# Second layer's normalisation split between ScalarE and VectorE, with ReLU applied as the transposed groups leave PSUM and the TensorE schedule regrouped to match

A Trainium2 kernel in raw Bass, reviewed for correctness before it was run.

## The reference

~~~python
import numpy as np
import jax
import jax.numpy as jnp
def _softmax(x, axis=-1):
    return jax.nn.softmax(x, axis=axis)
def _gelu(x):
    return jax.nn.gelu(x, approximate=True)
def _silu(x):
    return jax.nn.silu(x)
def _sigmoid(x):
    return jax.nn.sigmoid(x)
def _layernorm(x, axis=-1, eps=1e-05):
    m = jnp.mean(x, axis=axis, keepdims=True)
    v = jnp.var(x, axis=axis, keepdims=True)
    return (x - m) / jnp.sqrt(v + eps)
def _scatter_add(tgt, idx, src, axis=0):
    return tgt.at[idx].add(src)
def _segment_sum(src, seg, n):
    return jax.ops.segment_sum(src, seg, n)
kernel_name = 'mk_adj_preln_d2_adj_r2_2d683a'
def setup_inputs(seed: int=0):
    np.random.seed(seed)
    _w = jnp.asarray
    def _rec_inputs():
        import jax
        import jax.numpy as jnp
        _gk = jax.random.key(seed)
        x = -0.000929 + 1 * jax.random.normal(jax.random.fold_in(_gk, 1), (4096, 128), jnp.float32)
        _a = jax.random.bernoulli(jax.random.fold_in(_gk, 2), 0.00390625, (4096, 4096))
        adj = _a.astype(jnp.int32)
        return (x, adj)
    x, adj = _rec_inputs()
    def _L0_gnn_setup():
        import jax
        import jax.numpy as jnp
        import numpy as np
        from jax import lax
        N = 4096
        F = 128
        CHUNK = 64
        key = jax.random.key(seed)
        kx, ka = jax.random.split(key)
        X = jax.random.normal(kx, (N, F), dtype=jnp.float32)
        adj = jax.random.randint(ka, (N, N), 0, 2, dtype=jnp.int32)
        return {'X': X, 'adj': adj}
    _L0_gnn_all = _L0_gnn_setup()
    _L0_gnn_in = {k: v for k, v in _L0_gnn_all.items() if k in ()}
    del _L0_gnn_all
    def _L1_gnn_setup():
        import jax, jax.numpy as jnp
        import numpy as np
        NEG_INF = -9000000000000000.0
        ALPHA = 0.2
        key = jax.random.key(seed)
        k1, k2, k3, k4 = jax.random.split(key, 4)
        N, F_IN, H, D = (4096, 128, 4, 32)
        h = jax.random.normal(k1, (N, F_IN), dtype=jnp.float32)
        adj = jax.random.randint(k2, (N, N), 0, 2, dtype=jnp.int32)
        W = jax.random.normal(k3, (F_IN, H * D), dtype=jnp.float32) * (1.0 / np.sqrt(F_IN))
        a = jax.random.normal(k4, (1, H, 2 * D), dtype=jnp.float32)
        return {'h': h, 'adj': adj, 'W': W, 'a': a}
    _L1_gnn_all = _L1_gnn_setup()
    _L1_gnn_in = {k: v for k, v in _L1_gnn_all.items() if k in ('W', 'a')}
    del _L1_gnn_all
    return {'x': x, 'adj': adj, 'L1_gnn_W': _L1_gnn_in['W'], 'L1_gnn_a': _L1_gnn_in['a']}
def reference(x, adj, L1_gnn_W, L1_gnn_a):
    import jax
    import jax.numpy as jnp
    def _L0_gnn_ref(X, adj):
        import jax
        import jax.numpy as jnp
        import numpy as np
        from jax import lax
        N = 4096
        F = 128
        CHUNK = 64
        neg = jnp.finfo(X.dtype).min
        mask = adj != 0
        n, f = X.shape
        def body(_, mrows):
            vals = jnp.max(jnp.where(mrows[:, :, None], X[None, :, :], neg), axis=1)
            has_nbr = jnp.any(mrows, axis=1)
            return (None, jnp.where(has_nbr[:, None], vals, jnp.zeros((), X.dtype)))
        _, out = lax.scan(body, None, mask.reshape(n // CHUNK, CHUNK, n))
        return out.reshape(n, f)
    def _L1_gnn_ref(h, adj, W, a):
        import jax, jax.numpy as jnp
        import numpy as np
        NEG_INF = -9000000000000000.0
        ALPHA = 0.2
        N = h.shape[0]
        H = a.shape[1]
        D = a.shape[2] // 2
        Wh = (h @ W).reshape(N, H, D)
        a_src = a[0, :, :D]
        a_dst = a[0, :, D:]
        s_src = jnp.einsum('nhd,hd->nh', Wh, a_src)
        s_dst = jnp.einsum('nhd,hd->nh', Wh, a_dst)
        e = s_src[:, None, :] + s_dst[None, :, :]
        e = jnp.where(e >= 0, e, ALPHA * e)
        e = jnp.where(adj[:, :, None] > 0, e, NEG_INF)
        attention = jax.nn.softmax(e, axis=1)
        h_prime = jnp.einsum('ijh,jhd->ihd', attention, Wh)
        return jax.nn.elu(h_prime.reshape(N, H * D))
    h = jnp.maximum(_layernorm(x, axis=-1), 0.0)
    x = x + _L0_gnn_ref(h, adj)
    h = jnp.maximum(_layernorm(x, axis=-1), 0.0)
    x = x + _L1_gnn_ref(h, adj, L1_gnn_W, L1_gnn_a)
    return x
_drawn_inputs = setup_inputs
def setup_inputs(seed=0):
    import zlib
    import numpy as np
    out = dict(_drawn_inputs(seed))
    spreads = {}
    factors = {}
    for name, (base, spread) in spreads.items():
        noise = np.random.default_rng([zlib.crc32(name.encode()), seed]).standard_normal(out[name].shape)
        drawn = base * np.exp(spread * noise) if base else spread * noise
        out[name] = jnp.asarray(drawn.astype(out[name].dtype))
    for name, factor in factors.items():
        out[name] = (out[name] * factor).astype(out[name].dtype)
    return out
~~~

## The kernel before

This version passed the check below.

Parts that the change does not touch are left out, as marked.

~~~python
import numpy as np
import concourse.bass as bass
from concourse import mybir
from contextlib import ExitStack
F32 = mybir.dt.float32
BF16 = mybir.dt.bfloat16
F16 = mybir.dt.float16
I32 = mybir.dt.int32
ALU = mybir.AluOpType
ACT = mybir.ActivationFunctionType
AX = mybir.AxisListType
P = 128
WIN = 4
DIAG = 256.0
SCALE = 4096.0
EPS = 1e-5
ALPHA = 0.2
NEG_INF = 9000000000000000.0
SPREAD = 60.0
LARGEST = 1e6
def hold(engine, semaphore, value, passed):
    engine.wait_ge(semaphore, value)
    engine.sem_inc(passed, 1)
def emit(nc, x_dram, adj_dram, w_dram, a_dram, out_dram):
    N, F = x_dram.shape
    H, D2 = a_dram.shape[1], a_dram.shape[2]
    D = D2 // 2
    NC = N // P
    GW = 512
    NG = N // GW
    GB = GW // P
    E = F + 2 * H
# ... lines 33 to 36 left out
    mask_dram = nc.dram_tensor("mask_t_dram", (N, N), BF16, kind="Internal").ap()
# ... lines 38 to 40 left out
    s_dram = nc.dram_tensor("s_dram", (H, N), F32, kind="Internal").ap()
    ctx = ExitStack()
    def sem(name):
        return ctx.enter_context(nc.semaphore(name))
    with ctx:
        def sb(name, shape, dt, where=ctx):
            return where.enter_context(nc.sbuf_tensor(name, shape, dt))
        banks = [ctx.enter_context(nc.psum_tensor(f"bank{i}", [P, 512], F32)) for i in range(8)]
# ... lines 49 to 59 left out
        def statistics(vec, link, blocks, sqrt_in_ready, sqrt_done, count):
# ... lines 61 to 66 left out
            link(last)
            nc.vector.tensor_scalar(rstd[:, r], mv[:, r, 1], EPS, None, ALU.add).then_inc(sqrt_in_ready, 1)
            link(nc.vector.tensor_scalar(vareps[:, r], mv[:, r, 1], EPS, -0.5, ALU.add, ALU.mult))
            vec.wait_ge(sqrt_done, count)
# ... lines 71 to 82 left out
        with first:
# ... lines 84 to 91 left out
            with scope:
# ... lines 93 to 133 left out
                NU = NG * NC // WIN
                NV = NU // 2
                STEPS = WIN * NU
# ... lines 137 to 141 left out
                LATE = NG + 2
                FREE = NG
# ... lines 144 to 165 left out
                MORE = 2 ** NG
                with nc.Block() as block:
                    @block.sync
                    def _(sp):
# ... lines 170 to 180 left out
                        def count(w, s, q):
# ... lines 182 to 188 left out
                            else:
                                sp.wait_ge(stat, 9 * w + 3)
                                sp.dma_start(maxrow[:], rowmax[:]).then_inc(maxrow_in, 16)
                        sp.dma_start(xs[:, 0:WIN, :], x_view[:, 0:WIN, :]).then_inc(x_in, 16)
                        sp.dma_start(adjs[0][:], adj_tiles(0, 0)).then_inc(adj_in[0], 16)
                        sp.dma_start(xs[:, WIN:NC, :], x_view[:, WIN:NC, :]).then_inc(x_rest_in, 16)
                        sp.dma_start(adjs[1][:], adj_tiles(0, 1)).then_inc(adj_in[1], 16)
                        sp.dma_start(w_ext[:, 0:F], w_dram).then_inc(w_in, 16)
                        sp.wait_ge(a_zero, 1)
                        for k in range(2):
# ... lines 199 to 207 left out
                    def _(act):
                        def convert(v, s, q):
# ... lines 210 to 212 left out
                            wait(act, turned, n - WIN + 1)
                            nc.scalar.copy(adj16[q][:], adjs[s][:, :, q * P:(q + 1) * P]).then_inc(adj16_ready, 1)
                        def mask_out_of_psum(v, s, q):
                            n = WIN * (2 * v + s) + q
                            if q == 0:
                                wait(act, mask_out[s], 16 * v)
                            act.wait_ge(turned, n + 1)
                            nc.scalar.copy(mask_t[s][:, q, :], turn_ps[q % 2]).then_inc(mask_ready, 1)
                        def code_out_of_psum(v, s, q):
                            n = WIN * (2 * v + s) + q
                            wait(act, pick_ready, 2 * (n - 1))
                            wait(act, rest_ready, n - 1)
                            act.wait_ge(coded, n + 1)
                            nc.scalar.copy(code[q % 2][:], code_ps[:]).then_inc(code_ready, 1)
                        def rest_code_out_of_psum(v, s, q):
                            u = 2 * v + s
# ... lines 229 to 232 left out
                            dst = rest_code[:, slot, q, :] if isinstance(slot, int) else \
                                rest_code[:, bass.ds(slot, 1), q, :].rearrange("p o i -> p (o i)")
                            nc.scalar.copy(dst, rest_code_ps[:]).then_inc(rest_code_ready, 1)
                        def later(fn, v, s, q, by):
                            k = WIN * s + q + by
                            if not (isinstance(v, int) and v == NV - 1 and k >= 2 * WIN):
                                fn(v + k // (2 * WIN), k // WIN % 2, k % WIN)
                        def pair(v, between):
                            for s in range(2):
                                for q in range(WIN):
# ... lines 243 to 245 left out
                                    rest_code_out_of_psum(v, s, q)
                        def sqrt(k, blocks):
                            act.wait_ge(var_ready, k + 1)
                            nc.scalar.activation(rstd[:, blocks], rstd[:, blocks], ACT.Sqrt).then_inc(sqrt_done, 1)
                        sqrt(0, slice(0, WIN))
                        for q in range(3):
# ... lines 252 to 258 left out
                    def _(pe):
# ... lines 260 to 275 left out
                        def make_code(v, s, q):
                            n = WIN * (2 * v + s) + q
                            pe.wait_ge(mask_ready, n + 1)
                            wait(pe, code_ready, n)
                            nc.tensor.matmul(code_ps[:], rank_w[:], mask_t[s][:, q, :], start=True, stop=True).then_inc(coded, 1)
                        def make_rest_code(v, s, q):
                            n = WIN * (2 * v + s) + q
# ... lines 283 to 287 left out
                            nc.tensor.matmul(rest_code_ps[:], rank_w[:], rest[q][:], start=(q == 0), stop=True,
                                             skip_group_check=True).then_inc(rest_coded, 1)
                        def near(v, s, q, r):
                            u = 2 * v + s
# ... lines 292 to 376 left out
                    def _(pool):
# ... lines 378 to 387 left out
                        def chunk_steps(c, seen):
# ... lines 389 to 398 left out
                            yield lambda: nc.gpsimd.tensor_tensor(flat(hparts[:, c, 1, :]), hc[:], flat(hparts[:, c, 0, :]),
                                                                  ALU.subtract).then_inc(h_ready, 1)
                        def pair(v, between):
                            end = isinstance(v, int) and v > 0
                            steps = [] if end else list(chunk_steps(WIN + v, 4 * v))
                            for s in range(2):
                                for q in range(WIN):
# ... lines 406 to 409 left out
                                    if k < len(steps):
                                        steps[k]()
                        nc.gpsimd.memset(ident[:], 0.0).then_inc(const_built, 1)
                        nc.gpsimd.memset(rank_w[:], 1.0).then_inc(const_built, 1)
                        pool.wait_ge(const_built, 2)
                        nc.gpsimd.affine_select(out=ident[:], in_=ident[:], compare_op=ALU.not_equal, fill=1.0,
                                                base=0, pattern=[[-1, P]], channel_multiplier=1).then_inc(const_built, 1)
                        nc.gpsimd.affine_select(out=rank_w[:], in_=rank_w[:], compare_op=ALU.is_gt, fill=0.0,
                                                base=0, pattern=[[1, P]], channel_multiplier=-1).then_inc(const_built, 1)
                        pool.wait_ge(const_built, 4)
                        nc.gpsimd.tensor_copy(ident16[:], ident[:]).then_inc(ident_built, 1)
                        nc.gpsimd.affine_select(out=rank_w[:], in_=rank_w[:], compare_op=ALU.not_equal, fill=DIAG,
                                                base=0, pattern=[[1, P]], channel_multiplier=-1).then_inc(rank_built, 1)
# ... lines 423 to 436 left out
                    def _(vec):
# ... lines 438 to 445 left out
                        def leftover_code(t):
                            slot = t % (2 * NG)
                            return rest_code[:, slot, :, :] if isinstance(slot, int) else \
                                rest_code[:, bass.ds(slot, 1), :, :].rearrange("p o q i -> p (o q) i")
                        def bits_value():
# ... lines 451 to 456 left out
                        def max_leftover(t):
                            before = vec.snap(n_over)
                            hold(vec, over_gathered, before + 1, vec_passed)
                            view = at(acc, t % NG, GW)
                            nc.vector.tensor_tensor(view, near_ps[0][:], view, ALU.max).then_inc(over_maxed, 1)
                            vec.reg_add(n_over, n_over, 1)
# ... lines 463 to 488 left out
                        def rest_picks(u, q):
# ... lines 490 to 492 left out
                            slot = u % (2 * NG)
                            src = rest_code[:, slot, q, :] if isinstance(slot, int) else \
                                rest_code[:, bass.ds(slot, 1), q, :].rearrange("p o i -> p (o i)")
                            for r in range(2):
                                nc.vector.tensor_scalar(rest_pick[q % 2][r][:], src, DIAG + r, None, ALU.is_equal
                                                        ).then_inc(rest_pick_ready, 1)
                        def near_max(u, q, r):
                            n = WIN * u + q
                            wait(vec, maxed, 2 * n + r)
                            vec.wait_ge(gathered, 2 * n + r + 1)
                            view = at(acc, u % NG, GW)
                            nc.vector.tensor_tensor(view, near_ps[r][:], view, ALU.max).then_inc(maxed, 1)
                        def rest_max(u, after):
                            view = at(acc, u % NG, GW)
                            for r in range(2):
                                wait(vec, rest_maxed, 2 * u + r)
# ... lines 509 to 541 left out
                        def count(w, s, place):
# ... lines 543 to 547 left out
                            if k == 0:
                                vec.wait_ge(last_in, 16 * NG * (w + 1))
                            else:
                                vec.wait_ge(stat, 9 * w + k)
                            if k == 0:
# ... lines 553 to 567 left out
                            elif k == 7:
                                nc.vector.tensor_reduce(top[:, 0:1], needy[:].rearrange("o k g -> o (k g)"), AX.X, ALU.add
                                                        ).then_inc(stat, 1)
                            else:
                                nc.vector.tensor_copy(need[:], top[:, 0:1]).then_inc(stat, 1)
                        def load(w):
                            hold(vec, stat, 9 * (w + 1), vec_passed)
                            vec.reg_mov(bits, vec.value_load(need[0:1, 0:1], min_val=0, max_val=MORE * MORE))
                        link = linker(vec, norm_chain)
                        vec.wait_ge(x_in, 16)
                        window = range(0, WIN)
                        statistics(vec, link, window, var_ready, sqrt_done, 1)
                        link(nc.vector.tensor_tensor(h[:], xs[:, 0:WIN, :], mv[:, 0:WIN, 0:1].to_broadcast([P, WIN, F]),
                                                     ALU.subtract))
                        link(nc.vector.tensor_tensor(h[:], h[:], rstd[:, 0:WIN].unsqueeze(2).to_broadcast([P, WIN, F]),
                                                     ALU.mult))
                        link(nc.vector.tensor_scalar(h[:], h[:], 0.0, SCALE, ALU.max, ALU.mult))
                        link(nc.vector.tensor_copy(hparts[:, 0:WIN, 0, :], h[:]))
                        link(nc.vector.tensor_tensor(hparts[:, 0:WIN, 1, :], h[:], hparts[:, 0:WIN, 0, :], ALU.subtract))
                        vec.sem_inc(h_ready, WIN)
                        for g in range(2 * NG):
                            nc.vector.memset(bit[:, g // NG, g % NG:g % NG + 1], float(2 ** g)).then_inc(bit_set, 1)
                        vec.wait_ge(x_rest_in, 16)
                        statistics(vec, link, range(WIN, NC), var_ready, sqrt_done, 2)
                        vec.sem_inc(rstd_ready, 1)
                        vec.wait_ge(acc_zero, 1)
                        vec.wait_ge(bit_set, 2 * NG)
                        picks(0, 0, 0)
                        walk(vec, pair, lambda w, s, q: count(w, s, q), load)
                        for g in range(NG - 2, NG):
                            pick_leftover(NG * (NG - 2) + g)
                            max_leftovers(NG * (NG - 2) + g)
                        for place in range(WIN * WIN):
                            count(NG - 1, 1, place)
                        load(NG - 1)
                        for g in range(NG):
                            pick_leftover(NG * (NG - 1) + g)
                            max_leftovers(NG * (NG - 1) + g)
                        taken = vec.snap(n_over)
                        hold(vec, over_maxed, taken + 1, vec_passed)
        second = ExitStack()
        with second:
            wh = sb("wh", [P, NC, E], F32, second)
            h2t = acc
            gmax = sb("gmax", [P, 2 * H], F32, second)
            flag = sb("flag", [P, 1], I32, second)
            scope = ExitStack()
            with scope:
                h2 = sb("h2", [P, NC, F], F32, scope)
                mean_rstd = sb("mean_rstd", [P, NC], F32, scope)
                lmax = sb("lmax", [P, 2 * H], F32, scope)
                test = sb("test", [P, 3], F32, scope)
                spread = sb("spread", [P, H], F32, scope)
                x1_ps, x1_done, stats_ready, h2_ready, h2t_ps, h2t_done = (
                    sem("x1_ps"), sem("x1_done"), sem("stats_ready"), sem("h2_ready"), sem("h2t_ps"), sem("h2t_done"))
                vec2, var2_ready, sqrt2_done, wh_ps, wh_by_vec, wh_by_act = (
                    sem("vec2"), sem("var2_ready"), sem("sqrt2_done"), sem("wh_ps"), sem("wh_by_vec"), sem("wh_by_act"))
                lmax_ready, gmax_ready = sem("lmax_ready"), sem("gmax_ready")
                wt_ps, wt_sb, wa_ps, wa_sb = sem("wt_ps"), sem("wt_sb"), sem("wa_ps"), sem("wa_sb")
                NW = NC // 2
                WV = 10
                HB = NC // 2
                HG = NG // 2
                with nc.Block() as block:
                    @block.tensor
                    def _(pe):
                        for g in range(NG):
                            if g >= 4:
                                pe.wait_ge(x1_done, g - 3)
                            for k in range(GB):
                                b = GB * g + k
                                last = nc.tensor.transpose(banks[g % 4][:, k * P:(k + 1) * P], acc[:, b * P:(b + 1) * P],
                                                           ident[:])
                            last.then_inc(x1_ps, 1)
                            if g == 3:
                                pe.wait_ge(w_in, 16)
                                nc.tensor.transpose(banks[4][:, 0:P], w_ext[:, 0:F], ident[:]).then_inc(wt_ps, 1)
                        pe.wait_ge(wt_sb, 1)
                        pe.wait_ge(a_in, 16 * 2 * H)
                        nc.tensor.matmul(banks[5][:, 0:2 * H], wt[:], a_diag[:], start=True, stop=True).then_inc(wa_ps, 1)
                        pe.wait_ge(x1_done, NG)
                        pe.wait_ge(wa_sb, 1)
                        for half in range(2):
                            for g in range(half * HG, (half + 1) * HG):
                                pe.wait_ge(h2_ready, GB * (g + 1))
                                if g >= 4:
                                    pe.wait_ge(h2t_done, g - 3)
                                for k in range(GB):
                                    last = nc.tensor.transpose(banks[4 + g % 4][:, k * P:(k + 1) * P],
                                                               h2[:, GB * g + k, :], ident[:])
                                last.then_inc(h2t_ps, 1)
                            for w in range(half * NW // 2, (half + 1) * NW // 2):
                                pe.wait_ge(h2t_done, (2 * w) // GB + 1)
                                if w >= 4:
                                    if w - 4 < WV:
                                        pe.wait_ge(wh_by_vec, w - 3)
                                    else:
                                        pe.wait_ge(wh_by_act, w - 3 - WV)
                                for k in range(2):
                                    c = 2 * w + k
                                    last = nc.tensor.matmul(banks[w % 4][:, k * E:(k + 1) * E], h2t[:, c * P:(c + 1) * P],
                                                            w_ext[:], start=True, stop=True)
                                last.then_inc(wh_ps, 1)
                    def copy_wh(engine_copy, w):
                        return engine_copy(wh[:, 2 * w:2 * w + 2, :],
                                           banks[w % 4][:, 0:2 * E].rearrange("p (k e) -> p k e", e=E))
                    @block.vector
                    def _(vec):
                        link = linker(vec, vec2)
                        for half in range(2):
                            r = slice(half * HB, (half + 1) * HB)
                            for g in range(half * HG, (half + 1) * HG + 1):
                                if g < (half + 1) * HG:
                                    vec.wait_ge(x1_ps, g + 1)
                                    view = xs[:, GB * g:GB * (g + 1), :]
                                    nc.vector.scalar_tensor_tensor(view, banks[g % 4][:].rearrange("p (b f) -> p b f", f=F),
                                                                   1.0 / SCALE, view, ALU.mult, ALU.add).then_inc(x1_done, 1)
                                if g > half * HG:
                                    vec.wait_ge(x1_done, g)
                                    for b in range(GB * (g - 1), GB * g):
                                        nc.vector.bn_stats(stats[:, b, :], xs[:, b, :]).then_inc(stats_ready, 1)
                            for b in range(half * HB, (half + 1) * HB):
                                vec.wait_ge(stats_ready, b + 1)
                                last = nc.vector.bn_aggr(mv[:, b, :], stats[:, b, :])
                            link(last)
                            nc.vector.tensor_scalar(rstd[:, r], mv[:, r, 1], EPS, None, ALU.add).then_inc(var2_ready, 1)
                            link(nc.vector.tensor_scalar(vareps[:, r], mv[:, r, 1], EPS, -0.5, ALU.add, ALU.mult))
                            vec.wait_ge(sqrt2_done, half + 1)
                            link(nc.vector.reciprocal(rstd[:, r], rstd[:, r]))
                            link(nc.vector.tensor_tensor(vareps[:, r], vareps[:, r], rstd[:, r], ALU.mult))
                            link(nc.vector.tensor_tensor(vareps[:, r], vareps[:, r], rstd[:, r], ALU.mult))
                            link(nc.vector.scalar_tensor_tensor(rstd[:, r], vareps[:, r], 1.5, rstd[:, r], ALU.add, ALU.mult))
                            nc.vector.scalar_tensor_tensor(mean_rstd[:, r], mv[:, r, 0], -1.0, rstd[:, r],
                                                           ALU.mult, ALU.mult).then_inc(var2_ready, 1)
                        for w in range(WV):
                            vec.wait_ge(wh_ps, w + 1)
                            copy_wh(nc.vector.tensor_copy, w).then_inc(wh_by_vec, 1)
                        vec.wait_ge(wh_by_vec, WV)
                        vec.wait_ge(wh_by_act, NW - WV)
                        dst = wh[:, :, F + H:E].rearrange("p c h -> p h c")
                        link(nc.vector.tensor_reduce(lmax[:, 0:H], dst, AX.X, ALU.max))
                        link(nc.vector.tensor_reduce(lmax[:, H:2 * H], dst, AX.X, ALU.min, negate=True))
                        vec.sem_inc(lmax_ready, 1)
                        vec.wait_ge(gmax_ready, 1)
                        link(nc.vector.tensor_tensor(spread[:], gmax[:, 0:H], gmax[:, H:2 * H], ALU.add))
                        link(nc.vector.tensor_reduce(test[:, 0:1], spread[:], AX.X, ALU.max))
                        link(nc.vector.tensor_reduce(test[:, 1:2], gmax[:], AX.X, ALU.max))
                        link(nc.vector.tensor_scalar(test[:, 0:1], test[:, 0:1], SPREAD, None, ALU.is_le))
                        link(nc.vector.tensor_scalar(test[:, 1:2], test[:, 1:2], LARGEST, None, ALU.is_le))
                        link(nc.vector.tensor_tensor(flag[:], test[:, 0:1], test[:, 1:2], ALU.mult))
                    @block.scalar
                    def _(act):
                        act.wait_ge(wt_ps, 1)
                        nc.scalar.copy(wt[:], banks[4][:, 0:P]).then_inc(wt_sb, 1)
                        def sqrt(half):
                            r = slice(half * HB, (half + 1) * HB)
                            act.wait_ge(var2_ready, 2 * half + 1)
                            nc.scalar.activation(rstd[:, r], rstd[:, r], ACT.Sqrt).then_inc(sqrt2_done, 1)
                        sqrt(0)
                        act.wait_ge(wa_ps, 1)
                        nc.scalar.copy(w_ext[:, F:E], banks[5][:, 0:2 * H]).then_inc(wa_sb, 1)
                        for half in range(2):
                            act.wait_ge(var2_ready, 2 * half + 2)
                            def normalise(b):
                                nc.scalar.activation(h2[:, b, :], xs[:, b, :], ACT.Relu, bias=mean_rstd[:, b:b + 1],
                                                     scale=rstd[:, b:b + 1]).then_inc(h2_ready, 1)
                            for g in range(half * HG, (half + 1) * HG + 1):
                                if g < (half + 1) * HG:
                                    for b in range(GB * g, GB * (g + 1)):
                                        normalise(b)
                                if g == 2:
                                    sqrt(1)
                                if g > half * HG:
                                    act.wait_ge(h2t_ps, g)
                                    nc.scalar.copy(h2t[:, (g - 1) * GW:g * GW], banks[4 + (g - 1) % 4][:]).then_inc(h2t_done, 1)
                        for w in range(WV, NW):
                            act.wait_ge(wh_ps, w + 1)
                            copy_wh(nc.scalar.copy, w).then_inc(wh_by_act, 1)
                    @block.gpsimd
                    def _(pool):
                        pool.wait_ge(lmax_ready, 1)
                        nc.gpsimd.partition_all_reduce(gmax[:], lmax[:], P, bass.bass_isa.ReduceOp.max).then_inc(gmax_ready, 1)
            narrow = nc.values_load(flag[0:1, 0:1], min_val=0, max_val=1)
            v = dict(locals())
            with nc.If(narrow == 1):
                factored_attention(nc, sem, sb, banks, v)
            with nc.Else():
                general_attention(nc, sem, sb, banks, v)
def factored_attention(nc, sem, sb, banks, v):
    N, F, H, D, NC, NG, GW, GB, E = (v[k] for k in ("N", "F", "H", "D", "NC", "NG", "GW", "GB", "E"))
    wh, h2t, xs, w_ext, gmax = v["wh"], v["h2t"], v["xs"], v["w_ext"], v["gmax"]
    mask_dram, out_dram = v["mask_dram"], v["out_dram"]
    NP = H // 2
    C1 = D + 1
    C3 = 3 * C1
    CG = 2 * C3
    CM = 2 * C3 + 2
    CV = 4 * C3 + 2
    OB = (0, 3 * C3 + 2)
    OD = (C3, 2 * C3 + 2)
    OG = (0, 2 * C3 + 2)
    PIECE = 8
    NPC = NC // PIECE
    NGB = 8
    BIG = float(2 ** 30)
    out_view = out_dram.rearrange("(b p) f -> p b f", p=P)
    mask_view = mask_dram.rearrange("(c p) i -> p c i", p=P)
    scope = ExitStack()
    with scope:
        vals = sb("vals", [P, NC * NP, CV], BF16, scope)
        ndcol = sb("ndcol", [P, NC, H], F32, scope)
        dbig = sb("dbig", [P, NC, H], F32, scope)
        amul = sb("amul", [P, NC, H], F32, scope)
        cmul = sb("cmul", [P, NC, H], F32, scope)
        mean = sb("mean", [P, F], F32, scope)
        mask = sb("mask", [P, NC, GW], BF16, scope)
        srow = sb("srow", [P, H, GW], F32, scope)
        mask_in = [sem(f"mask_in{i}") for i in range(NPC)]
        srow_in = [sem(f"srow_in{a}") for a in range(NP)]
        s_dram = v["s_dram"]
        def load(sp, g, p):
            sp.dma_start(mask[:, p * PIECE:(p + 1) * PIECE, :],
                         mask_view[:, p * PIECE:(p + 1) * PIECE, bass.ts(g, GW)]).then_inc(mask_in[p], 16)
        def rows(sp, g, a):
            sp.dma_start(srow[:, 2 * a:2 * a + 2, :],
                         s_dram[2 * a:2 * a + 2, bass.ts(g, GW)].partition_broadcast(P)).then_inc(srow_in[a], 16)
        prep = ExitStack()
        with prep:
# ... lines 796 to 805 left out
            full, full_by_pool, high_done, second_ready, mid_done = (
                sem(n) for n in ("full", "full_by_pool", "high_done", "second_ready", "mid_done"))
            s_rows = h2t[0:H, :]
            NQ = 4
            QC = NC // NQ
# ... lines 811 to 825 left out
            with nc.Block() as block:
                @block.sync
                def _(sp):
# ... lines 829 to 833 left out
                    for a in range(NP):
                        rows(sp, 0, a)
                @block.tensor
                def _(pe):
                    for g in range(NG):
                        if g >= 4:
                            pe.wait_ge(s_sb, g - 3)
                        nc.tensor.matmul(banks[4 + g % 4][0:H, :], w_ext[:, F:F + H], h2t[:, g * GW:(g + 1) * GW],
                                         start=True, stop=True).then_inc(s_ps, 1)
                    pe.wait_ge(ones_ready, 1)
                    for c in range(NC):
                        last = nc.tensor.matmul(banks[0][:, 0:F], ones[:], wh[:, c, 0:F], start=(c == 0), stop=(c == NC - 1))
                    last.then_inc(mean_ps, 1)
                @block.gpsimd
# ... lines 848 to 857 left out
                def _(act):
# ... lines 859 to 861 left out
                    for g in range(NG):
                        act.wait_ge(s_ps, g + 1)
                        nc.scalar.copy(s_rows[:, g * GW:(g + 1) * GW], banks[4 + g % 4][0:H, :]).then_inc(s_sb, 1)
                    def high(i, q):
                        if i == 0:
                            act.wait_ge(full, 2 * (q + 1))
                        else:
                            act.wait_ge(full_by_pool, 2 * (q + 1))
                        for k in range(2):
                            src, dst = piece(i, q, k, 0)
                            nc.scalar.copy(dst, src).then_inc(high_done, 1)
                    def middle(i, q, n):
                        for k in range(2):
                            act.wait_ge(second_ready, 2 * n + k + 1)
                            src, dst = piece(i, q, k, 1)
                            nc.scalar.copy(dst, src).then_inc(mid_done, 1)
                    order = [(0, q) for q in range(NQ)] + [(1, q) for q in range(NQ)]
                    for n in range(2 * NQ + 1):
# ... lines 880 to 891 left out
                def _(vec):
# ... lines 893 to 897 left out
                    dmax = gmax[:, 0:H].unsqueeze(1).to_broadcast([P, NC, H])
                    link(nc.vector.tensor_tensor(bexp[:], wh[:, :, F + H:E], dmax, ALU.subtract))
                    link(nc.vector.tensor_scalar(dexp[:], bexp[:], ALPHA, None, ALU.mult))
                    vec.sem_inc(exp_in, 2)
# ... lines 902 to 909 left out
                    link(nc.vector.tensor_tensor(zm[:], z0[:], z5[:], ALU.max))
                    link(nc.vector.tensor_tensor(amul[:], z0[:], zm[:], ALU.subtract))
                    link(nc.vector.tensor_tensor(cmul[:], z5[:], zm[:], ALU.subtract))
                    vec.sem_inc(exp_in, 2)
                    def second(i, q, n):
                        for k in range(2):
                            vec.wait_ge(high_done, 2 * n + k + 1)
                            src, dst = piece(i, q, k, 0)
                            nc.vector.tensor_tensor(src, src, dst, ALU.subtract).then_inc(second_ready, 1)
                    def third(i, q, n):
                        for k in range(2):
                            vec.wait_ge(mid_done, 2 * n + k + 1)
                            src, dst = piece(i, q, k, 1)
                            last = nc.vector.tensor_tensor(piece(i, q, k, 2)[1], src, dst, ALU.subtract)
                        return last
                    order = [(0, q) for q in range(NQ)] + [(1, q) for q in range(NQ)]
# ... lines 926 to 932 left out
                    vec.wait_ge(mean_done, 1)
        step = [sb(f"step{i}", [P, GW], BF16, scope) for i in range(8)]
        hmat = [sb(f"hmat{i}", [P, GW], BF16, scope) for i in range(NGB)]
        own = sb("own", [P, GB, 2 * CG], F32, scope)
        all_ = sb("all", [P, GB, CM], F32, scope)
# ... lines 938 to 951 left out
        U = 2 * NC
# ... lines 953 to 987 left out
        LSUM = 2 * 8 + 1 + 2 * 3
        LPG = 2 * (LSUM + 2) + 4
        by_act = [(c, k) for c in range(NC) for k in range(2) if k == 1 or c % 2 == 1]
        NS = len(by_act)
        assert NS % len(step) == 0
        with nc.Block() as block:
# ... lines 994 to 1038 left out
            def _(act):
                act.sem_inc(cleared, 6)
                def steps(g, s, a, n, first):
# ... lines 1042 to 1044 left out
                    if not first or n >= len(step):
                        before_c, before_k = by_act[n - len(step)]
                        act.wait_ge(hmat_ready, U * s + 2 * before_c + before_k + 1 - (U if n < len(step) else 0))
                    nc.scalar.activation(step[n % len(step)][:], srow[:, 2 * a + k, :], ACT.Relu,
                                         bias=dbig[:, c, 2 * a + k:2 * a + k + 1], scale=BIG).then_inc(step_ready, 1)
                def clear(s):
                    act.wait_ge(fin_free, s + 1)
                    hold(act, swept, s + 1, apass)
                    for b in range(GB):
                        nc.scalar.copy(own[:, b, :], banks[b][:, 0:2 * CG]).then_inc(cleared, 1)
                    for b in range(2):
                        nc.scalar.copy(all_[:, 2 * b:2 * b + 2, :],
# ... lines 1057 to 1117 left out
            def _(pool):
# ... lines 1119 to 1126 left out
                def wait(semaphore, value, static):
                    pool.wait_ge(semaphore, value) if static else hold(pool, semaphore, value, ppass)
                def finish(g, a, s, base, static):
                    link = linked(base, static)
# ... lines 1131 to 1155 left out
def general_attention(nc, sem, sb, banks, v):
    N, F, H, D, NC, NG, GW, GB, E = (v[k] for k in ("N", "F", "H", "D", "NC", "NG", "GW", "GB", "E"))
# ... lines 1158 to 1160 left out
    with scope:
# ... lines 1162 to 1178 left out
        VL = 3 + 6 * H + 3
        with nc.Block() as block:
# ... lines 1181 to 1189 left out
            def _(pe):
                pe.wait_ge(wrep_ready, 1)
                for h in range(H):
                    for g in range(NG):
# ... lines 1194 to 1196 left out
                        nc.tensor.matmul(banks[n % 4][:], wrep[:, h, :], h2t[:, g * GW:(g + 1) * GW],
                                         start=True, stop=True).then_inc(drow_ps, 1)
                pe.wait_ge(drow_done, NG * H)
                with pe.Fori(0, NC) as b:
# ... lines 1201 to 1217 left out
            def _(act):
                for n in range(NG * H):
                    act.wait_ge(drow_ps, n + 1)
                    nc.scalar.copy(drow[:, n // NG, (n % NG) * GW:(n % NG + 1) * GW], banks[n % 4][:]).then_inc(drow_done, 1)
                with act.Fori(0, NC) as b:
                    for h in range(H):
# ... lines 1224 to 1227 left out
                        for g in range(NG):
                            act.wait_ge(p_ps, NG * i + g + 1)
                            if h > 0 and g == 0:
                                act.wait_ge(pv, i)
                            nc.scalar.copy(pt[:, g * GW:(g + 1) * GW], banks[g % 2][:]).then_inc(p_evac, 1)
                    act.wait_ge(s_elu, b + 1)
                    nc.scalar.activation(neg[:], neg[:], ACT.Exp).then_inc(elu_exp, 1)
            @block.vector
            def _(vec):
                nc.vector.tensor_copy(wrep[:], w_ext[:, F + H:E].unsqueeze(2).to_broadcast([P, H, P])).then_inc(wrep_ready, 1)
                vec.wait_ge(drow_done, NG * H)
                vec.sem_inc(arow_free, 1)
# ... lines 1240 to 1273 left out
_INS = ["x", "adj", "L1_gnn_W", "L1_gnn_a"]
def kernel(**inputs):
# ... lines 1276 to 1281 left out
    for name in _INS:
        a = _np.ascontiguousarray(inputs[name])
        arrays[f"in_{name}"] = a
        args.append(nc.dram_tensor(f"in_{name}", a.shape, _mybir.dt.from_np(a.dtype), kind="ExternalInput").ap())
    out = nc.dram_tensor("out_x", inputs["x"].shape, _mybir.dt.float32, kind="ExternalOutput").ap()
# ... lines 1287 to 1290 left out
~~~

## The change

The second layernorm's per-block scale and shift, with its ReLU, ran entirely on ScalarE, which also evacuates every transposed `h2` group. The change gives the second 16 blocks to VectorE as one subtract-and-multiply per block. It moves ReLU into ScalarE's PSUM evacuation, where it costs nothing extra and is harmless for blocks already rectified. TensorE now starts the second half's transposes earlier and interleaves the first half's `wh` matmuls with them, so the three engines overlap better.

~~~diff
--- before.py
+++ after.py
@@ -617,10 +617,11 @@
                 mean_rstd = sb("mean_rstd", [P, NC], F32, scope)
                 lmax = sb("lmax", [P, 2 * H], F32, scope)
                 test = sb("test", [P, 3], F32, scope)
                 spread = sb("spread", [P, H], F32, scope)
-                x1_ps, x1_done, stats_ready, h2_ready, h2t_ps, h2t_done = (
-                    sem("x1_ps"), sem("x1_done"), sem("stats_ready"), sem("h2_ready"), sem("h2t_ps"), sem("h2t_done"))
+                x1_ps, x1_done, stats_ready, h2t_ps, h2t_done = (
+                    sem("x1_ps"), sem("x1_done"), sem("stats_ready"), sem("h2t_ps"), sem("h2t_done"))
+                h2_by_act, h2_by_vec = sem("h2_by_act"), sem("h2_by_vec")
                 vec2, var2_ready, sqrt2_done, wh_ps, wh_by_vec, wh_by_act = (
                     sem("vec2"), sem("var2_ready"), sem("sqrt2_done"), sem("wh_ps"), sem("wh_by_vec"), sem("wh_by_act"))
                 lmax_ready, gmax_ready = sem("lmax_ready"), sem("gmax_ready")
                 wt_ps, wt_sb, wa_ps, wa_sb = sem("wt_ps"), sem("wt_sb"), sem("wa_ps"), sem("wa_sb")
@@ -646,29 +647,39 @@
                         pe.wait_ge(a_in, 16 * 2 * H)
                         nc.tensor.matmul(banks[5][:, 0:2 * H], wt[:], a_diag[:], start=True, stop=True).then_inc(wa_ps, 1)
                         pe.wait_ge(x1_done, NG)
                         pe.wait_ge(wa_sb, 1)
-                        for half in range(2):
-                            for g in range(half * HG, (half + 1) * HG):
-                                pe.wait_ge(h2_ready, GB * (g + 1))
-                                if g >= 4:
-                                    pe.wait_ge(h2t_done, g - 3)
-                                for k in range(GB):
-                                    last = nc.tensor.transpose(banks[4 + g % 4][:, k * P:(k + 1) * P],
-                                                               h2[:, GB * g + k, :], ident[:])
-                                last.then_inc(h2t_ps, 1)
-                            for w in range(half * NW // 2, (half + 1) * NW // 2):
-                                pe.wait_ge(h2t_done, (2 * w) // GB + 1)
-                                if w >= 4:
-                                    if w - 4 < WV:
-                                        pe.wait_ge(wh_by_vec, w - 3)
-                                    else:
-                                        pe.wait_ge(wh_by_act, w - 3 - WV)
-                                for k in range(2):
-                                    c = 2 * w + k
-                                    last = nc.tensor.matmul(banks[w % 4][:, k * E:(k + 1) * E], h2t[:, c * P:(c + 1) * P],
-                                                            w_ext[:], start=True, stop=True)
-                                last.then_inc(wh_ps, 1)
+                        def turn_h2(g):
+                            if g < HG:
+                                pe.wait_ge(h2_by_act, GB * (g + 1))
+                            else:
+                                pe.wait_ge(h2_by_vec, GB * (g + 1 - HG))
+                            if g >= 4:
+                                pe.wait_ge(h2t_done, g - 3)
+                            for k in range(GB):
+                                last = nc.tensor.transpose(banks[4 + g % 4][:, k * P:(k + 1) * P],
+                                                           h2[:, GB * g + k, :], ident[:])
+                            last.then_inc(h2t_ps, 1)
+                        def make_wh(w):
+                            pe.wait_ge(h2t_done, (2 * w) // GB + 1)
+                            if w >= 4:
+                                if w - 4 < WV:
+                                    pe.wait_ge(wh_by_vec, w - 3)
+                                else:
+                                    pe.wait_ge(wh_by_act, w - 3 - WV)
+                            for k in range(2):
+                                c = 2 * w + k
+                                last = nc.tensor.matmul(banks[w % 4][:, k * E:(k + 1) * E], h2t[:, c * P:(c + 1) * P],
+                                                        w_ext[:], start=True, stop=True)
+                            last.then_inc(wh_ps, 1)
+                        for g in range(HG):
+                            turn_h2(g)
+                        for g in range(HG, NG):
+                            turn_h2(g)
+                            for w in range(2 * (g - HG), 2 * (g - HG) + 2):
+                                make_wh(w)
+                        for w in range(NW // 2, NW):
+                            make_wh(w)
                     def copy_wh(engine_copy, w):
                         return engine_copy(wh[:, 2 * w:2 * w + 2, :],
                                            banks[w % 4][:, 0:2 * E].rearrange("p (k e) -> p k e", e=E))
                     @block.vector
@@ -696,10 +707,14 @@
                             link(nc.vector.reciprocal(rstd[:, r], rstd[:, r]))
                             link(nc.vector.tensor_tensor(vareps[:, r], vareps[:, r], rstd[:, r], ALU.mult))
                             link(nc.vector.tensor_tensor(vareps[:, r], vareps[:, r], rstd[:, r], ALU.mult))
                             link(nc.vector.scalar_tensor_tensor(rstd[:, r], vareps[:, r], 1.5, rstd[:, r], ALU.add, ALU.mult))
-                            nc.vector.scalar_tensor_tensor(mean_rstd[:, r], mv[:, r, 0], -1.0, rstd[:, r],
-                                                           ALU.mult, ALU.mult).then_inc(var2_ready, 1)
+                            if half == 0:
+                                nc.vector.scalar_tensor_tensor(mean_rstd[:, r], mv[:, r, 0], -1.0, rstd[:, r],
+                                                               ALU.mult, ALU.mult).then_inc(var2_ready, 1)
+                        for b in range(HB, NC):
+                            nc.vector.tensor_scalar(h2[:, b, :], xs[:, b, :], mv[:, b, 0:1], rstd[:, b:b + 1],
+                                                    ALU.subtract, ALU.mult).then_inc(h2_by_vec, 1)
                         for w in range(WV):
                             vec.wait_ge(wh_ps, w + 1)
                             copy_wh(nc.vector.tensor_copy, w).then_inc(wh_by_vec, 1)
                         vec.wait_ge(wh_by_vec, WV)
@@ -725,22 +740,25 @@
                             nc.scalar.activation(rstd[:, r], rstd[:, r], ACT.Sqrt).then_inc(sqrt2_done, 1)
                         sqrt(0)
                         act.wait_ge(wa_ps, 1)
                         nc.scalar.copy(w_ext[:, F:E], banks[5][:, 0:2 * H]).then_inc(wa_sb, 1)
-                        for half in range(2):
-                            act.wait_ge(var2_ready, 2 * half + 2)
-                            def normalise(b):
+                        act.wait_ge(var2_ready, 2)
+                        def normalise(g):
+                            for b in range(GB * g, GB * (g + 1)):
                                 nc.scalar.activation(h2[:, b, :], xs[:, b, :], ACT.Relu, bias=mean_rstd[:, b:b + 1],
-                                                     scale=rstd[:, b:b + 1]).then_inc(h2_ready, 1)
-                            for g in range(half * HG, (half + 1) * HG + 1):
-                                if g < (half + 1) * HG:
-                                    for b in range(GB * g, GB * (g + 1)):
-                                        normalise(b)
-                                if g == 2:
-                                    sqrt(1)
-                                if g > half * HG:
-                                    act.wait_ge(h2t_ps, g)
-                                    nc.scalar.copy(h2t[:, (g - 1) * GW:g * GW], banks[4 + (g - 1) % 4][:]).then_inc(h2t_done, 1)
+                                                     scale=rstd[:, b:b + 1]).then_inc(h2_by_act, 1)
+                        def turned_group(g):
+                            act.wait_ge(h2t_ps, g + 1)
+                            nc.scalar.activation(h2t[:, g * GW:(g + 1) * GW], banks[4 + g % 4][:], ACT.Relu
+                                                 ).then_inc(h2t_done, 1)
+                        for g in range(HG):
+                            normalise(g)
+                            if g == 2:
+                                sqrt(1)
+                            if g > 0:
+                                turned_group(g - 1)
+                        for g in range(HG - 1, NG):
+                            turned_group(g)
                         for w in range(WV, NW):
                             act.wait_ge(wh_ps, w + 1)
                             copy_wh(nc.scalar.copy, w).then_inc(wh_by_act, 1)
                     @block.gpsimd
~~~

## The check

The check is the build for the chip, then a run in the instruction-level simulator with its race detector on. The run must end, and the outputs must be finite and agree with the reference within bounds. The ways it can end:

A. it passes
B. a data race: two accesses to the same memory (SBUF, PSUM or DRAM) that nothing orders, a PSUM bank conflict among them
C. a semaphore race: a wait that different increments can meet, or an increment or clear that is not ordered with a wait and can change what the wait sees
D. deadlock or hang: instructions wait on each other for ever, whether the build finds the cycle, the simulator stops, or the run times out
E. NaN or inf turns up in an output or on the way
F. wrong values: finite, but they differ from the reference by more than the check allows
G. a read of memory that was never written or still holds another tile's data, or an access out of bounds
H. the build refuses the kernel: no space, an operand or instruction that the hardware rules do not allow, or a check of the builder such as low-precision accumulation
I. the chip stops the program with an error

## The review, before the run

Constants: NC=32, NG=8, GB=4, HG=4, HB=16, NW=16, WV=10, E=136.

**Deadlock, the first risk, since all three streams were reordered.**
- ScalarE runs `normalise(0)`, `normalise(1)`, `turned_group(0)`, `normalise(2)`, `sqrt(1)`, `turned_group(1)`, `normalise(3)`, `turned_group(2)`, then groups 3 to 7.
- `turned_group(0)` needs TensorE's group 0, which stands behind `pe.wait_ge(x1_done, NG)`. VectorE issues all eight x1 additions before it waits for `sqrt2_done` at 2, so there is no cycle.
- `sqrt(1)` waits for `var2_ready` at 3. Half 0 increments it twice and half 1 once before the square root. The dropped fourth increment no longer has a waiter.
- Once VectorE is past `sqrt2_done` at 2, its 16 `h2` instructions wait for no other engine, so `h2_by_vec` then always reaches 16 before the `wh` copies begin.

**Counts.**
- `h2_by_act` reaches 16, against TensorE waits of 4, 8, 12 and 16.
- `h2_by_vec` reaches 16, against `GB * (g + 1 - HG)`, also 4, 8, 12 and 16 for g=4..7.
- `turned_group` runs for 0..2 in the first loop and for 3..7 through `range(HG - 1, NG)`. Each group runs once and `h2t_done` reaches 8.
- TensorE makes w=0,1 after group 4, 2,3 after group 5, 4,5 after group 6, 6,7 after group 7, then 8..15. All 16 are made once and in order.
- `wh_by_vec` reaches 10, and w=13 waits for 10. `wh_by_act` reaches 6, and w=14 and w=15 wait for 1 and 2.
- Each new semaphore has one incrementing engine, so increments from two engines cannot satisfy one wait.

**PSUM banks.**
- Bank `4 + g % 4` is rewritten for g≥4 only after `h2t_done >= g - 3`, which is the evacuation of group g−4.
- Banks 4 and 5 also held the `wt` and `wa` results. TensorE waits for `wt_sb` and `wa_sb` before group 0.
- Banks 0..3 are free of x1 data after `x1_done >= 8`. Their reuse for w≥4 follows the copy of w−4.
- Interleaving `make_wh` with `turn_h2` keeps the two uses on disjoint banks. Two 136-column results fit in 512 columns, and neither accumulates.

**SBUF ordering.**
- `h2` blocks 0..15 are written by ScalarE and 16..31 by VectorE, which are disjoint. TensorE waits for the matching semaphore.
- VectorE reads `rstd[:, b:b + 1]` after the linked final `scalar_tensor_tensor`. The Trainium skill's VectorE page warns that a same-engine scalar operand can be stale without a semaphore. `link` serves that purpose here, as it does for the neighbouring dependent steps, though its body is not shown.
- `mv` is covered by `link(last)` after `bn_aggr`. `xs` is covered by VectorE's own `wait_ge(x1_done, 8)`.
- `sqrt(1)` writes `rstd` columns 16..31 while ScalarE's normalise reads columns 0..15.
- `h2t` aliases `acc`. All x1 transposes of `acc` have finished before group 0 is transposed, so ScalarE's writes cannot overtake those reads.
- `mean_rstd[:, 16:32]` is now never written. Its only shown reader is `normalise`, for blocks 0..15.

**Operands and build.**
- `mv[:, b, 0:1]` and `rstd[:, b:b + 1]` are both [P,1] fp32. The VectorE page allows two pointer scalars of one dtype. Every operand starts at partition 0.
- `ACT.Relu` without a bias follows the existing `ACT.Sqrt` call. A ScalarE read of fp32 PSUM is legal.
- The total rises by one semaphore. The full count is not visible, so a small risk against the limit remains.

**Numerics.** Half 1 computes `(x - mean) * rstd`, transposes it and rectifies it. ReLU is elementwise, so it commutes with the transpose. Half 0 is rectified twice, which changes nothing. The rounding differs from `x*rstd - mean*rstd` only at fp32 level.

**Least trusted place:** the ScalarE sequence around `sqrt(1)`, because VectorE's second half, and therefore TensorE groups 4 to 7, depend on it. The trace above closes it.

A 93%, B 2%, C 1%, D 1%, E 0.5%, F 1%, G 0.5%, H 0.8%, I 0.2%.

Forecast: A

## The result

The version passed the check.

## An earlier try

An earlier version of this change failed with a semaphore race:

~~~text
SemaphoreRace: PE (I-8122) waits for semaphore $149 h2_ready >= 16, which can be met by Activation (I-8442) (incremented it to 13), Activation (I-8443) (incremented it to 14), Activation (I-8444) (incremented it to 15), Activation (I-8445) (incremented it to 16) and also by DVE (I-8359) (incremented it to 17), DVE (I-8360) (incremented it to 18), DVE (I-8361) (incremented it to 19), DVE (I-8362) (incremented it to 20), DVE (I-8363) (incremented it to 21), DVE (I-8364) (incremented it to 22), DVE (I-8365) (incremented it to 23), DVE (I-8366) (incremented it to 24), DVE (I-8367) (incremented it to 25), DVE (I-8368) (incremented it to 26), DVE (I-8369) (incremented it to 27), DVE (I-8370) (incremented it to 28), DVE (I-8371) (incremented it to 29), DVE (I-8372) (incremented it to 30): on hardware the wait may pass after either.
~~~

From that version to this one:

~~~diff
--- before.py
+++ after.py
@@ -612,20 +612,21 @@
             gmax = sb("gmax", [P, 2 * H], F32, second)
             flag = sb("flag", [P, 1], I32, second)
             scope = ExitStack()
             with scope:
                 h2 = sb("h2", [P, NC, F], F32, scope)
                 mean_rstd = sb("mean_rstd", [P, NC], F32, scope)
                 lmax = sb("lmax", [P, 2 * H], F32, scope)
                 test = sb("test", [P, 3], F32, scope)
                 spread = sb("spread", [P, H], F32, scope)
-                x1_ps, x1_done, stats_ready, h2_ready, h2t_ps, h2t_done = (
-                    sem("x1_ps"), sem("x1_done"), sem("stats_ready"), sem("h2_ready"), sem("h2t_ps"), sem("h2t_done"))
+                x1_ps, x1_done, stats_ready, h2t_ps, h2t_done = (
+                    sem("x1_ps"), sem("x1_done"), sem("stats_ready"), sem("h2t_ps"), sem("h2t_done"))
+                h2_by_act, h2_by_vec = sem("h2_by_act"), sem("h2_by_vec")
                 vec2, var2_ready, sqrt2_done, wh_ps, wh_by_vec, wh_by_act = (
                     sem("vec2"), sem("var2_ready"), sem("sqrt2_done"), sem("wh_ps"), sem("wh_by_vec"), sem("wh_by_act"))
                 lmax_ready, gmax_ready = sem("lmax_ready"), sem("gmax_ready")
                 wt_ps, wt_sb, wa_ps, wa_sb = sem("wt_ps"), sem("wt_sb"), sem("wa_ps"), sem("wa_sb")
                 NW = NC // 2
                 WV = 10
                 HB = NC // 2
                 HG = NG // 2
                 with nc.Block() as block:
@@ -642,19 +643,22 @@
                             if g == 3:
                                 pe.wait_ge(w_in, 16)
                                 nc.tensor.transpose(banks[4][:, 0:P], w_ext[:, 0:F], ident[:]).then_inc(wt_ps, 1)
                         pe.wait_ge(wt_sb, 1)
                         pe.wait_ge(a_in, 16 * 2 * H)
                         nc.tensor.matmul(banks[5][:, 0:2 * H], wt[:], a_diag[:], start=True, stop=True).then_inc(wa_ps, 1)
                         pe.wait_ge(x1_done, NG)
                         pe.wait_ge(wa_sb, 1)
                         def turn_h2(g):
-                            pe.wait_ge(h2_ready, GB * (g + 1))
+                            if g < HG:
+                                pe.wait_ge(h2_by_act, GB * (g + 1))
+                            else:
+                                pe.wait_ge(h2_by_vec, GB * (g + 1 - HG))
                             if g >= 4:
                                 pe.wait_ge(h2t_done, g - 3)
                             for k in range(GB):
                                 last = nc.tensor.transpose(banks[4 + g % 4][:, k * P:(k + 1) * P],
                                                            h2[:, GB * g + k, :], ident[:])
                             last.then_inc(h2t_ps, 1)
                         def make_wh(w):
                             pe.wait_ge(h2t_done, (2 * w) // GB + 1)
                             if w >= 4:
@@ -703,19 +707,19 @@
                             link(nc.vector.reciprocal(rstd[:, r], rstd[:, r]))
                             link(nc.vector.tensor_tensor(vareps[:, r], vareps[:, r], rstd[:, r], ALU.mult))
                             link(nc.vector.tensor_tensor(vareps[:, r], vareps[:, r], rstd[:, r], ALU.mult))
                             link(nc.vector.scalar_tensor_tensor(rstd[:, r], vareps[:, r], 1.5, rstd[:, r], ALU.add, ALU.mult))
                             if half == 0:
                                 nc.vector.scalar_tensor_tensor(mean_rstd[:, r], mv[:, r, 0], -1.0, rstd[:, r],
                                                                ALU.mult, ALU.mult).then_inc(var2_ready, 1)
                         for b in range(HB, NC):
                             nc.vector.tensor_scalar(h2[:, b, :], xs[:, b, :], mv[:, b, 0:1], rstd[:, b:b + 1],
-                                                    ALU.subtract, ALU.mult).then_inc(h2_ready, 1)
+                                                    ALU.subtract, ALU.mult).then_inc(h2_by_vec, 1)
                         for w in range(WV):
                             vec.wait_ge(wh_ps, w + 1)
                             copy_wh(nc.vector.tensor_copy, w).then_inc(wh_by_vec, 1)
                         vec.wait_ge(wh_by_vec, WV)
                         vec.wait_ge(wh_by_act, NW - WV)
                         dst = wh[:, :, F + H:E].rearrange("p c h -> p h c")
                         link(nc.vector.tensor_reduce(lmax[:, 0:H], dst, AX.X, ALU.max))
                         link(nc.vector.tensor_reduce(lmax[:, H:2 * H], dst, AX.X, ALU.min, negate=True))
                         vec.sem_inc(lmax_ready, 1)
@@ -735,19 +739,19 @@
                             act.wait_ge(var2_ready, 2 * half + 1)
                             nc.scalar.activation(rstd[:, r], rstd[:, r], ACT.Sqrt).then_inc(sqrt2_done, 1)
                         sqrt(0)
                         act.wait_ge(wa_ps, 1)
                         nc.scalar.copy(w_ext[:, F:E], banks[5][:, 0:2 * H]).then_inc(wa_sb, 1)
                         act.wait_ge(var2_ready, 2)
                         def normalise(g):
                             for b in range(GB * g, GB * (g + 1)):
                                 nc.scalar.activation(h2[:, b, :], xs[:, b, :], ACT.Relu, bias=mean_rstd[:, b:b + 1],
-                                                     scale=rstd[:, b:b + 1]).then_inc(h2_ready, 1)
+                                                     scale=rstd[:, b:b + 1]).then_inc(h2_by_act, 1)
                         def turned_group(g):
                             act.wait_ge(h2t_ps, g + 1)
                             nc.scalar.activation(h2t[:, g * GW:(g + 1) * GW], banks[4 + g % 4][:], ACT.Relu
                                                  ).then_inc(h2t_done, 1)
                         for g in range(HG):
                             normalise(g)
                             if g == 2:
                                 sqrt(1)
                             if g > 0:
~~~

## Why

**The handover of `h2` to TensorE decides the case.** `h2` now has two writers. ScalarE writes blocks 0 to 15 with `.then_inc(h2_by_act, 1)`, and VectorE writes blocks 16 to 31 with `.then_inc(h2_by_vec, 1)`. `turn_h2` waits on `h2_by_act` for g below 4 and on `h2_by_vec` with `GB * (g + 1 - HG)` above that. Each count belongs to one engine working in block order, so a value of 16 in `h2_by_act` can only mean that blocks 0 to 15 are written.

The earlier try had both engines increment one `h2_ready`, and the race detector refused PE's wait `h2_ready >= 16`. That is `turn_h2(3)`, since `GB * (3 + 1)` is 16.

The code explains why the message begins at 13. VectorE's blocks wait for `vec.wait_ge(sqrt2_done, half + 1)`, which at half 1 needs `sqrt(1)`. ScalarE issues `sqrt(1)` after `normalise(2)`, so its first 12 increments precede every VectorE increment. Nothing orders `normalise(3)`, which gives 13 to 16, against VectorE. Twelve from ScalarE and four from VectorE also make 16, and TensorE could then transpose blocks 12 to 15 before they are written.

In the simulated order VectorE's increments came later, from 17 up. The detector objected to the order that was possible, not to the one that occurred. The diff from that try to this version shows only the split of the semaphore and its matching waits, and this version passes.

**Progress.** ScalarE issues `sqrt(1)` inside the loop at `if g == 2:`, ahead of `turned_group(4)`. Suppose it stood after the last loop over `turned_group`. ScalarE would stop at `act.wait_ge(h2t_ps, g + 1)` for g=4, before its square root. TensorE would stop in `turn_h2(4)` at the wait for `h2_by_vec`, and VectorE at `sqrt2_done`, before its blocks. That would be a deadlock (not run).

VectorE's order matters in the same way. Its loop `for b in range(HB, NC)` stands before the `wh` copies. If the copies came first, VectorE would wait for `wh_ps` while TensorE stood in `turn_h2(4)`, ahead of `make_wh(0)` (not run).

**PSUM reuse.** Bank `4 + g % 4` is rewritten from g=4 on only after `pe.wait_ge(h2t_done, g - 3)`, the evacuation of group g−4. `make_wh` uses banks 0 to 3, behind `pe.wait_ge(x1_done, NG)` for w below 4 and behind `wh_by_vec` or `wh_by_act` for w−4 after that.

**Counts after the dropped increment.** `var2_ready` now ends at 3 instead of 4. The remaining waits are 1, 2 and 3, so none is left unmet.

**Values.** VectorE writes `(x - mean) * rstd` without ReLU. The ReLU comes from `banks[4 + g % 4][:], ACT.Relu` on evacuation. Applying it again to the first half changes nothing. Had the plain `nc.scalar.copy` stayed, the second half would have reached `wh` with its negative values (not run). `mean_rstd[:, 16:32]` is no longer written, and the one reader shown covers blocks 0 to 15.

**Not settled.** No run leaves out the bank waits, the `link` calls or the ReLU on evacuation, so their need rests on reading. The body of `linker` is not shown. The message lists 14 of VectorE's 16 increments, and nothing shown says why. No timing is shown, so whether the overlap improved is open.

## On a chip

No run on a chip is shown. The Trainium skill's page "PSUM — Partial Sum Buffer" says the chip does not arbitrate between two engines in one bank and quadrant but raises an error, so the bank reuse rests on the `x1_done`, `wt_sb`, `wa_sb`, `h2t_done`, `wh_by_vec` and `wh_by_act` waits in the code. The same-engine reads of `rstd` and `mv` as scalars rest on `link`, whose body is left out.

## The review in hindsight

The forecast was right. The step that matches the evidence is "Each new semaphore has one incrementing engine, so increments from two engines cannot satisfy one wait." The earlier try failed on exactly that, and the split is all the printed diff to this version shows.

The counts behind the step hold: 16 increments on each semaphore against waits of 4, 8, 12 and 16. The claim that "The dropped fourth increment no longer has a waiter" holds as well.

The review named the ScalarE sequence around `sqrt(1)` as least trusted, which its trace supports, and gave the reason for the semaphore split a single line. It did not work out what a shared count would have allowed. Placing `sqrt(1)` after `normalise(2)` would have shown that 12 ScalarE increments are fixed before VectorE starts its blocks and that the last four are not.

The semaphore budget it left open is closed by the successful build.

## What to carry to other kernels

When work signalled by one engine is divided between two, check every wait on the old semaphore: if its value can be made up from more than one set of increments, the wait does not prove which blocks are ready. Give each producer its own semaphore, and restart the second producer's thresholds from its own first block. A run in which the increments happen to arrive in the wanted order is no defence, because the race detector judges the orders that the program allows.
